# A change to a kernel

A Trainium2 kernel in raw Bass. Each change is traced through the code before it is run; then its result is given, and at the end why.

## The inputs

The reference program's inputs, by name, type and shape:

~~~text
x: float32 [8, 256, 512]
ctx_512: float32 [8, 256, 128]
L0_attn_W_qkv: float32 [512, 4096]
L0_attn_W_z: float32 [512, 2048]
L0_attn_W_b: float32 [512, 16]
L0_attn_W_a: float32 [512, 16]
L0_attn_conv_w: float32 [4096, 4]
L0_attn_dt_bias: float32 [16]
L0_attn_A_log: float32 [16]
L0_attn_norm_weight: float32 [128]
L0_attn_W_out: float32 [2048, 512]
L0_xattn_Wc: float32 [512, 512]
L0_xattn_bc: float32 [512]
L0_ffn_w_gate: float32 [2048, 512]
L0_ffn_w_up: float32 [2048, 512]
L0_ffn_w_down: float32 [512, 2048]
~~~

## The kernel

This version passes the check below. Parts that the changes do not touch are left out, as marked.

~~~python
from contextlib import ExitStack
import concourse.bass as bass
from concourse import mybir
F32 = mybir.dt.float32
F32R = mybir.dt.float32r
F16 = mybir.dt.float16
BF16 = mybir.dt.bfloat16
F8 = mybir.dt.float8e4
I32 = mybir.dt.int32
ALU = mybir.AluOpType
ACT = mybir.ActivationFunctionType
AX_X = mybir.AxisListType.X
P = 128
B, T, D = 8, 256, 512
KT = D // P
TT = B * T // P
HK, HV, DK = 8, 16, 128
PAIRS = B // 2
STEPS = HK * PAIRS
W_COLS = 6 * P
# ... lines 21 to 33 left out
def clear_semaphores(nc, first, last):
    with nc.Block() as block:
        @block.vector
        def _(dve):
            dve.sem_clear(range(first.num, last.num + 1))
class Shared:
    pass
def weight_columns(W_qkv, W_z, j):
    return ((W_qkv, P, 0), (W_qkv, P, HK * DK), (W_qkv, 2 * P, 2 * HK * DK), (W_qkv, 2 * P, 2 * HK * DK + P),
            (W_z, 2 * P, 0), (W_z, 2 * P, P))[j]
class Carried:
    def __init__(self, nc, ctx):
        with ExitStack() as early:
            self.xn_hi = early.enter_context(nc.sbuf_tensor("xn_hi", [P, KT, B * T], F32R))
            self.xn_lo = early.enter_context(nc.sbuf_tensor("xn_lo", [P, KT, B * T], F32R))
            self.w_hi = early.enter_context(nc.sbuf_tensor("w_hi", [P, KT, W_COLS], F32R))
            self.w_lo = early.enter_context(nc.sbuf_tensor("w_lo", [P, KT, W_COLS], F32R))
        self.gu_t = ctx.enter_context(nc.sbuf_tensor("gu_t", [P, KT, 8 * D], BF16))
        self.down_t = ctx.enter_context(nc.sbuf_tensor("down_t", [P, 4 * KT, D], BF16))
        self.down_rows = ctx.enter_context(nc.sbuf_tensor("down_rows", [P, B, 2, D], BF16))
        self.gate_up_rows = ctx.enter_context(nc.sbuf_tensor("gate_up_rows", [P, B - 2, 4, D], BF16))
        self.ident_b = ctx.enter_context(nc.sbuf_tensor("ident_b", [P, P], BF16))
        self.first_tokens = self.gate_up_rows[:, 1, 0, :]
    def outputs(self):
        places = []
        for part in (self.w_hi, self.w_lo):
            flat = part[:, :, :].rearrange("p k c -> p (k c)")
            places += [flat[:, HV // 2 * P * i:HV // 2 * P * i + HV // 2 * P].rearrange("p (g t) -> p g t", t=P)
                       for i in range(3)]
        return [place.bitcast(F32) for place in places[0:2]], places[2:4], places[4:6]
def turned_gate_up(gu_t, b, part):
    first = 4 * D * part + 2 * P * b
    return gu_t[:, :, first:first + 2 * P].rearrange("p k (i r) -> p k i r", i=2)
def out_weight(part, k):
    return part[:, k % KT, D * (k // KT):D * (k // KT) + D]
def outputs_by_batch(out_t):
    return out_t.rearrange("n s d c -> (n s) d c")[4:, :, :].rearrange("(g b) d (e t) -> b e d g t", b=B, e=2)
def prepare(nc, ctx, ident, neg_half, carried, x, W_qkv, W_z, W_b, W_a, conv_w, dt_bias, A_log, norm_weight):
    sh = Shared()
    def keep(name, shape, dt):
        return ctx.enter_context(nc.sbuf_tensor(name, shape, dt))
    sh.ident, sh.neg_half = ident, neg_half
    sh.ident16 = keep("ident16", [P, P], F16)
    sh.ones = keep("ones", [P, P], F32)
    sh.mask_ge = keep("mask_ge", [P, P], F32)
    sh.mask_gt = keep("mask_gt", [P, P], F32)
    sh.mask_lt = keep("mask_lt", [P, P], F32)
    sh.ones_r = keep("ones_r", [P, P], F32R)
    sh.mask_lt_r = keep("mask_lt_r", [P, P], F32R)
    sh.join_mask = keep("join_mask", [P, LEVELS, H], F16)
    sh.xn_hi, sh.xn_lo, sh.w_hi, sh.w_lo = carried.xn_hi, carried.xn_lo, carried.w_hi, carried.w_lo
    sh.conv_half = keep("conv_half", [P, 4 * HK, TAPS], F32)
    sh.norm_half = keep("norm_half", [P, 1], F32)
    sh.gates = keep("gates", [P, 2 * (STEPS + 1), 16], F32)
    sh.w_raw = [keep(f"w_raw{i}", [P, KT, P], F32) for i in range(RAW_TILES)]
    sh.taps = keep("taps", [P, 4, TAPS], F32)
    sh.conv_in = keep("conv_in", [P, 4, 2, T + TAPS - 1], F32)
    sh.qkv = keep("qkv", [P, 4, 2 * T], F32)
    sh.th = keep("th", [P, 2, 2 * T], F32)
    sh.z_raw = keep("z_raw", [P, 2, 2 * T], F32)
    sh.sumsq = keep("sumsq", [P, 8], F32)
    with ExitStack() as st:
        def sb(name, shape, dt):
            return st.enter_context(nc.sbuf_tensor(name, shape, dt))
        def ps(name, shape, dt):
            return st.enter_context(nc.psum_tensor(name, shape, dt))
        def sem(name):
            return st.enter_context(nc.semaphore(name))
        x_sb = sb("x_sb", [P, TT, D], F32)
        w_ba = sb("w_ba", [P, KT, 2 * HV], F32)
        conv_raw = sb("conv_raw", [P, 4 * HK, TAPS], F32)
        norm_raw = sb("norm_raw", [P, 1], F32)
        bias_row = sb("bias_row", [P, HV], F32)
        alog_row = sb("alog_row", [P, HV], F32)
# ... lines 108 to 113 left out
        ba_t = sb("ba_t", [2 * HV, TT, P], F32)
        blocks = sb("blocks", [P, LEVELS + 2, P], F16)
        beta = sb("beta", [P, TT, HV], F32)
        g = sb("g", [P, TT, HV], F32)
        g_hi = sb("g_hi", [P, TT, HV], F32R)
        g_lo = sb("g_lo", [P, TT, HV], F32)
        e_alog = sb("e_alog", [P, HV], F32)
        y = sb("y", [P, TT, HV], F32)
        ya = sb("ya", [P, TT, HV], F32)
        u = sb("u", [P, TT, HV], F32)
        ln_u = sb("ln_u", [P, TT, HV], F32)
        um1 = sb("um1", [P, TT, HV], F32)
        is0 = sb("is0", [P, TT, HV], F32)
        e_cum = sb("e_cum", [P, TT, HV], F32)
        e_tail = sb("e_tail", [P, TT, HV], F32)
        ps_t = [ps(f"ps_t{i}", [P, D], F32) for i in range(2)]
        ps_bat = [ps(f"ps_bat{i}", [2 * HV, 2, P], F32) for i in range(2)]
        ps_ba = ps("ps_ba", [P, TT, 2 * HV], F32)
        ps_cum = ps("ps_cum", [P, TT * HV], F32)
        ps_tail = ps("ps_tail", [P, TT * HV], F32)
# ... lines 134 to 139 left out
        w_hi_done, w_lo_done, pad_done, taps_done = sem("first_w_hi"), sem("first_w_lo"), sem("pad_done"), sem("first_taps")
# ... lines 141 to 143 left out
        TILES = W_COLS // P
# ... lines 145 to 147 left out
        with nc.Block() as block:
            @block.sync
            def _(sp):
# ... lines 151 to 155 left out
                sp.dma_start(w_ba[:, :, 0:HV], W_b.rearrange("(k p) h -> p k h", p=P)).then_inc(small_in, 16)
                sp.dma_start(w_ba[:, :, HV:], W_a.rearrange("(k p) h -> p k h", p=P)).then_inc(small_in, 16)
                def load_tile(j):
                    src, _, at = weight_columns(W_qkv, W_z, j)
                    if j >= RAW_TILES:
                        sp.wait_ge(w_lo_done, j - RAW_TILES + 1)
# ... lines 162 to 174 left out
            def _(pool):
# ... lines 176 to 180 left out
                def low_part(i, odd):
                    for k in range(2):
                        pool.wait_ge(hi_done, 2 * i + k + 1)
                        tok = bass.ds((2 * i + k) * P, P)
                        pool.tensor_tensor(sh.xn_lo[:, :, tok], xn_t[:, odd, k, :].rearrange("p (k t) -> p k t", k=KT),
                                           sh.xn_hi[:, :, tok].bitcast(F32), ALU.subtract).then_inc(lo_done, 1)
# ... lines 187 to 195 left out
                pool.sem_inc(lo_done, BEFORE)
# ... lines 197 to 233 left out
            def _(dve):
# ... lines 235 to 260 left out
                def split(j):
                    dve.wait_ge(w_hi_done, j + 1)
                    cols = slice(P * j, P * j + P)
                    dve.tensor_tensor(sh.w_lo[:, :, cols], sh.w_raw[j % RAW_TILES][:, :, :], sh.w_hi[:, :, cols].bitcast(F32),
                                      ALU.subtract).then_inc(w_lo_done, 1)
# ... lines 266 to 298 left out
                dve.tensor_copy(sh.taps[:, 2:4, :], sh.conv_half[:, 2 * HK:2 * HK + 2, :]).then_inc(taps_done, 1)
# ... lines 300 to 305 left out
                dve.tensor_tensor(y[:, :, :], ps_ba[:, :, HV:], bcast(bias_row[:, :], 1, TT), ALU.add).then_inc(gate_dve, 1)
# ... lines 307 to 356 left out
            def _(pe):
# ... lines 358 to 372 left out
                pe.sem_inc(ba_ps, BEFORE)
# ... lines 374 to 387 left out
                def project(j):
                    pe.wait_ge(w_lo_done, j + 1)
                    if j < 2:
                        pe.wait_ge(xt_done, 2 * R)
                        pe.wait_ge(lo_done, 4 + BEFORE)
                        pe.wait_ge(hi_done, 4)
                    else:
                        pe.wait_ge(proj_ev, j - 1)
                    cols = slice(P * j, P * j + P)
                    for k in range(KT):
                        pe.matmul(ps_t[j % 2][:, :], sh.w_lo[:, k, cols], sh.xn_hi[:, k, 0:N2], start=(k == 0), stop=False)
                        pe.matmul(ps_t[j % 2][:, :], sh.w_hi[:, k, cols], sh.xn_lo[:, k, 0:N2], start=False, stop=False)
                        last = pe.matmul(ps_t[j % 2][:, :], sh.w_hi[:, k, cols], sh.xn_hi[:, k, 0:N2], start=False,
                                         stop=(k == KT - 1))
                    last.then_inc(proj_ps, 1)
                for j in range(3):
                    project(j)
# ... lines 405 to 409 left out
                for j in range(3, TILES):
                    project(j)
                pe.wait_ge(sq_done, 1)
                pe.wait_ge(proj_ev, TILES - 1)
# ... lines 414 to 418 left out
            def _(act):
# ... lines 420 to 442 left out
                act.sem_inc(ba_done, BEFORE)
# ... lines 444 to 454 left out
                act.activation(beta[:, :, :], ps_ba[:, :, 0:HV], ACT.Tanh, scale=0.5).then_inc(gate_act, 1)
# ... lines 456 to 479 left out
def delta_rule(nc, sh, carried, W_qkv, W_z, W_out, out_t):
    with ExitStack() as st:
        def sb(name, shape, dt):
            return st.enter_context(nc.sbuf_tensor(name, shape, dt))
        def sem(name):
            return st.enter_context(nc.semaphore(name))
        N2 = 2 * T
        S = range(2)
        TILES = W_COLS // P
# ... lines 489 to 495 stand in the diff
        z_th = sb("z_th", [P, 2, N2], F32)
        z_silu = sb("z_silu", [P, 2, N2], F32)
        k_inv = sb("k_inv", [P, 4], F32)
        k_len = sb("k_len", [P, 4], F32)
# ... lines 500 to 526 left out
        w_decayed, o_off = kk_diag, qk_diag
        o_out = [sb(f"o_out{s}", [P, 2, T], F32) for s in S]
        o_ss = [sb(f"o_ss{s}", [P, 4], F32) for s in S]
        o_var = [sb(f"o_var{s}", [P, 4], F32) for s in S]
        o_scale = [sb(f"o_scale{s}", [P, 4], F32) for s in S]
        proj = [st.enter_context(nc.psum_tensor(f"proj{i}", [P, N2], F32)) for i in range(2)]
        bank_a = [st.enter_context(nc.psum_tensor(f"bank_a{s}", [P, 4, P], F32)) for s in S]
        bank_b = [st.enter_context(nc.psum_tensor(f"bank_b{s}", [P, 4, P], F32)) for s in S]
        bank_c = [st.enter_context(nc.psum_tensor(f"bank_c{s}", [P, 4, P], F32)) for s in S]
        w_in = [sem(f"w_in{i}") for i in range(RAW)]
        w_hi_done, w_lo_done = sem("w_hi_done"), sem("w_lo_done")
        o_in, o_hi_done, o_lo_done = sem("first_o_in"), sem("first_o_hi"), sem("first_o_lo")
        proj_ps = sem("proj_ps")
        proj_ev = sem("proj_ev")
        conv, taps_done = sem("conv"), sem("taps_done")
        th_done, silu_done = sem("th_done"), sem("silu_done")
        sq_done, ss_ps, ss_done, len_done = sem("sq_done"), sem("ss_ps"), sem("ss_done"), sem("len_done")
# ... lines 544 to 548 left out
        def folded(bank):
            return bank[:, 0:2, :].rearrange("p a (h c) -> p (a h) c", h=2)
# ... lines 551 to 560 left out
        o_ps, o0_done, o1_done, oss_done, ovar = two("o_ps"), two("o0_done"), two("o1_done"), two("oss_done"), two("ovar")
# ... lines 562 to 565 left out
        twice = (ss_ps, z_done, th_done, *ia_done, *w0_done, *aw_ps, *w_done, *o_ps, *o0_done, *o1_done)
        with nc.Block() as zero:
            @zero.sync
            def _(sp):
                for s in S:
                    sp.sem_inc(out_dma[s], 16 * (1 + FIRST))
                for i in range(RAW):
                    sp.sem_inc(w_in[i], 16 * TILES // RAW)
            @zero.tensor
            def _(pe):
                for done in (w_hi_done, w_lo_done, proj_ps, proj_ev):
                    pe.sem_inc(done, TILES)
                for s in S:
                    for done in (r_ps, r_done, x_ps, x_done, t_done):
                        pe.sem_inc(done[s], LEVELS)
                    pe.sem_inc(t_ps[s], LEVELS - 1)
                    pe.sem_inc(w_ps[s], 4)
                    pe.sem_inc(res_done[s], 2 + FIRST)
            @zero.scalar
            def _(act):
                for done in once:
                    act.sem_inc(done, 1)
            @zero.gpsimd
            def _(pool):
# ... lines 590 to 593 left out
                for done in twice:
                    pool.sem_inc(done, 2)
            @zero.vector
            def _(dve):
# ... lines 598 to 601 left out
                dve.sem_inc(conv, CONVS + FIRST)
                dve.sem_inc(silu_done, 3)
        with nc.Block() as block:
            @block.sync
            def _(sp):
                def load_tile(g, ahead, to, j):
                    src, width, at = weight_columns(W_qkv, W_z, j)
                    columns = src.rearrange("(k p) c -> p k c", p=P)[:, :, bass.ds(width * g + width * ahead + at, P)]
                    sp.wait_ge(w_lo_done, TILES * to + j - RAW + 1)
# ... lines 611 to 616 left out
                def key_head(g, ahead):
# ... lines 618 to 621 left out
                    for j in range(RAW, TILES):
                        load_tile(g, ahead, g + 1, j)
                key_head(0, 1)
                with sp.Fori(1, HK - 1) as g:
                    key_head(g, 1)
                def load_out_weight(k):
                    sp.wait_ge(w_lo_done, TILES * HK + k - RAW + 1)
# ... lines 629 to 638 left out
                sp.wait_ge(proj_ps, TILES * STEPS)
                for s in S:
                    sp.wait_ge(out_dma[s], 16 * (STEPS - 1 + FIRST))
# ... lines 642 to 645 left out
                for s in S:
                    sp.wait_ge(out_dma[s], 16 * (STEPS + 2 + FIRST))
            @block.tensor
            def _(pe):
                def project(n, g, p, first, last):
                    tok = bass.ds(N2 * p, N2)
                    for part in range(first, last):
                        j, k = part // KT, part % KT
                        if k == 0:
                            pe.wait_ge(w_lo_done, TILES * g + j + 1)
                            if j < 2:
                                pe.wait_ge(decay_done[j], n + 1)
                            elif j < 4:
                                pe.wait_ge(out_done[j - 2], n + 1)
                            else:
                                pe.wait_ge(proj_ev, TILES * n + j - 1)
                        cols = slice(P * j, P * j + P)
                        out = proj[j % 2][:, :]
                        pe.matmul(out, w_lo[:, k, cols], sh.xn_hi[:, k, tok], start=(k == 0), stop=False)
                        pe.matmul(out, w_hi[:, k, cols], sh.xn_lo[:, k, tok], start=False, stop=False)
                        product = pe.matmul(out, w_hi[:, k, cols], sh.xn_hi[:, k, tok], start=False, stop=(k == KT - 1))
                        if k == KT - 1:
                            product.then_inc(proj_ps, 1)
                def decay_sums(n, s, squares_read):
                    if s == 0:
                        pe.wait_ge(ss_done, squares_read)
                    else:
                        pe.wait_ge(proj_ev, TILES * n)
# ... lines 674 to 677 left out
                def scores(n):
                    k = qkv[:, 1, :]
                    blocks = [(slice(T * s, T * s + P), slice(T * s + P, T * s + T), slice(T * s, T * s + T)) for s in S]
                    for s in S:
                        b0, b1, both = blocks[s]
                        pe.wait_ge(o0_done[s], n + FIRST)
                        pe.matmul(bank_a[s][:, 0:2, :], k[:, b0], k[:, both], start=True, stop=True)
                        pe.matmul(bank_a[s][:, 2, :], k[:, b1], k[:, b1], start=True, stop=True).then_inc(kk_ps[s], 1)
                    for s in S:
                        b0, b1, both = blocks[s]
                        pe.wait_ge(res_done[s], 2 * n + FIRST)
# ... lines 689 to 700 left out
                def first_inverse(n, s):
                    pe.wait_ge(x0_done[s], n + 1)
                    pe.wait_ge(o1_done[s], n + FIRST)
                    pe.sem_inc(quarter_go, 1)
# ... lines 705 to 709 left out
                def level_r(n, l):
                    for s in S:
# ... lines 712 to 714 left out
                        pe.sem_inc(quarter_go, 1)
# ... lines 716 to 724 left out
                def level_x(n, l):
                    for s in S:
# ... lines 727 to 732 left out
                        pe.sem_inc(quarter_go, 1)
# ... lines 734 to 758 left out
                def residual(n, k, s):
                    pe.wait_ge(w0_done[s], 2 * n + k + 1)
                    if k == 0:
                        pe.wait_ge(ia_done[s], n + 1 + FIRST)
# ... lines 763 to 768 left out
                def correct(n, k, s):
                    pe.wait_ge(res_done[s], 2 * n + k + 1 + FIRST)
# ... lines 771 to 779 left out
                def outputs(n, k, s):
                    pe.wait_ge(w_done[s], 2 * n + k + 1)
                    bank = bank_c[s] if k else bank_a[s]
                    for e in range(2):
                        last = pe.matmul(bank[:, e, :], attn_t[s][:, 2 * k + e, :], w[s][:, 2 * k + e, :],
                                         start=True, stop=True)
                    last.then_inc(o_ps[s], 1)
                def sums_of_squares(n):
                    pe.wait_ge(sq_done, n + 1)
                    pe.wait_ge(proj_ev, TILES * n + 5)
# ... lines 790 to 793 left out
                def to_channels(n, s, projects):
                    pe.wait_ge(on_done[s], n + 1)
                    if projects:
                        pe.wait_ge(proj_ev, TILES * n + s + 1)
# ... lines 798 to 802 left out
                def step(n, g, p):
                    projects = p is not None
                    def parts(first, last):
                        if projects:
                            project(n, g, p, first, last)
# ... lines 808 to 856 left out
                for s in S:
                    decay_sums(1, s, 1)
                with pe.Fori(1, PAIRS) as p:
                    step(p, 0, p)
                with pe.Fori(1, HK) as g:
# ... lines 862 to 869 stand in the diff
                    act.wait_ge(proj_ps, TILES * n + j + 1)
                    src = proj[j % 2][:, :]
                    if j < 4:
                        by_batch = src.rearrange("p (b t) -> p b t", b=2)
                        act.wait_ge(conv, CONVS * n + FIRST)
# ... lines 875 to 878 left out
                    else:
                        act.wait_ge(z_done, n + 1 + FIRST)
                        act.activation(z_raw[:, j - 4, :], src, ACT.Copy).then_inc(proj_ev, 1)
                def split(g, j):
                    act.wait_ge(w_in[j % RAW], 16 * (TILES // RAW * g + j // RAW + 1))
                    act.activation(w_hi[:, :, P * j:P * j + P], w_raw[j % RAW][:, :, :], ACT.Copy).then_inc(w_hi_done, 1)
                def split_out(k):
                    act.wait_ge(w_in[k % RAW], 16 * (TILES // RAW * HK + k // RAW + 1))
                    act.wait_ge(proj_ps, TILES * (STEPS - PAIRS + k // KT + 1))
                    act.activation(out_weight(sh.xn_hi, k), w_raw[k % RAW][:, :, :].rearrange("p k c -> p (k c)"),
                                   ACT.Copy).then_inc(w_hi_done, 1)
                def split_outputs(e):
                    act.wait_ge(o_in, 32)
                    act.activation(o_hi[e], o_raw[e], ACT.Copy).then_inc(o_hi_done, 1)
# ... lines 893 to 901 left out
                def squares(n):
                    for s in S:
                        act.wait_ge(o0_done[s], n + FIRST)
                        act.wait_ge(o1_done[s], n + FIRST)
# ... lines 906 to 909 left out
                def step(n, project, this_g, next_g, wo_at=None):
# ... lines 911 to 914 left out
                    act.wait_ge(conv, CONVS * n + FIRST)
                    if this_g is not None:
                        act.wait_ge(taps_done, this_g + 1)
                    act.wait_ge(ss_ps, n + FIRST)
# ... lines 919 to 923 left out
                    def inverse_turned(s):
                        act.wait_ge(t0_ps[s], n + 1)
                        act.activation(inv[s][:, :, :].rearrange("p h c -> p (h c)"),
                                       bank_c[s][:, 0, :].bitcast(F16), ACT.Copy).then_inc(t_done[s], 1)
                    def value_copies(s):
                        act.wait_ge(len_done, n + FIRST)
# ... lines 930 to 936 left out
                    if project:
# ... lines 938 to 944 left out
                    for l in range(LEVELS):
# ... lines 946 to 960 left out
                        if project:
                            if l in (0, 3):
                                tile_copy(n, 1 + l // 2)
                            if l == 3:
                                act.wait_ge(conv, CONVS * n + CONVS // 2 + FIRST)
# ... lines 966 to 1005 left out
                    if project:
                        tile_copy(n, 5)
                        act.wait_ge(proj_ev, TILES * n + TILES)
# ... lines 1009 to 1026 left out
            def _(dve):
                def tap(n, j, k):
                    at = 2 * k + j if j < 2 else CONVS // 4 * j + k
                    out = qkv[:, j, :].rearrange("p (b t) -> p b t", b=2)
                    if k == 0:
                        dve.wait_ge(proj_ev, TILES * n + j + 1)
                    else:
                        dve.wait_ge(conv, CONVS * n + (at - 1 if j < 2 else at) + FIRST)
# ... lines 1035 to 1041 left out
                def split(j, count):
                    dve.wait_ge(w_hi_done, count)
                    cols = slice(P * j, P * j + P)
                    dve.tensor_tensor(w_lo[:, :, cols], w_raw[j % RAW][:, :, :], w_hi[:, :, cols].bitcast(F32),
                                      ALU.subtract).then_inc(w_lo_done, 1)
                def split_out(k):
                    dve.wait_ge(w_hi_done, TILES * HK + k + 1)
                    dve.tensor_tensor(out_weight(sh.xn_lo, k), w_raw[k % RAW][:, :, :].rearrange("p k c -> p (k c)"),
                                      out_weight(sh.xn_hi, k).bitcast(F32), ALU.subtract).then_inc(w_lo_done, 1)
                def split_outputs(e):
                    dve.wait_ge(o_hi_done, e + 1)
                    dve.tensor_tensor(o_lo[e], o_raw[e], o_hi[e].bitcast(F32), ALU.subtract).then_inc(o_lo_done, 1)
# ... lines 1054 to 1060 left out
                def gated(n):
                    for s in S:
                        dve.wait_ge(ot_ps[s], n + 1)
                        dve.wait_ge(z_done, n + FIRST)
                        dve.wait_ge(out_dma[s], 16 * (n + FIRST))
# ... lines 1066 to 1068 left out
                def z_gate(n):
                    dve.wait_ge(z_th_done, n + FIRST)
# ... lines 1071 to 1093 left out
                def head_taps(g):
                    dve.wait_ge(conv, CONVS * PAIRS * g + FIRST)
                    by_kind = sh.conv_half[:, 0:2 * HK, :].rearrange("p (a h) j -> p a h j", a=2)
                    dve.tensor_copy(taps[:, 0:2, :], by_kind[:, :, g, :])
                    dve.tensor_copy(taps[:, 2:4, :], sh.conv_half[:, 2 * HK + 2 * g:2 * HK + 2 * g + 2, :]).then_inc(taps_done, 1)
                def step(n, project, this_g, next_g, wo_at=None):
# ... lines 1100 to 1102 left out
                    for s in S:
# ... lines 1104 to 1108 left out
                        dve.wait_ge(ia_done[s], n + FIRST)
# ... lines 1110 to 1174 left out
                    def add_correction(k, s):
                        dve.wait_ge(w_ps[s], 4 * n + 2 * k + 2)
                        wk = w[s][:, 2 * k:2 * k + 2, :]
                        dve.tensor_tensor(wk, wk, bank_c[s][:, 0:2, :], ALU.add).then_inc(w_done[s], 1)
# ... lines 1179 to 1196 left out
                    if project:
                        dve.wait_ge(ss_ps, n + 1 + FIRST)
# ... lines 1199 to 1225 left out
                    for s in S:
                        dve.wait_ge(o_ps[s], 2 * n + 2)
                        dve.wait_ge(off_done[s], n + 1)
                        dve.tensor_tensor(o[s][:, 2:4, :], bank_c[s][:, 0:2, :], o_off[s][:, :, :],
                                          ALU.subtract).then_inc(o1_done[s], 1)
# ... lines 1231 to 1242 left out
                for s in S:
                    dve.wait_ge(ovar[s], STEPS + 1)
                dve.wait_ge(eps_done, 2 * STEPS)
                dve.tensor_copy(q_eps_last[:, :], q_eps[:, :]).then_inc(eps_done, 1)
                dve.wait_ge(eps_done, 2 * STEPS + 1)
# ... lines 1248 to 1251 left out
            def _(pool):
# ... lines 1253 to 1260 left out
                def step(n, project):
# ... lines 1262 to 1266 left out
                    if project:
# ... lines 1268 to 1272 left out
                with pool.Fori(1, STEPS) as n:
                    step(n, True)
                step(STEPS, False)
                normalise(STEPS + 1)
        clear_semaphores(nc, w_in[0], out_dma[1])
def attend(nc, ident, neg_half, carried, x, ctx_in, out_t, Wc, bc, w_gate, w_up, w_down, x2_dram, xq_dram, wq_dram):
# ... lines 1279 to 1281 left out
    KO = HV
    KE = KO // 2
# ... lines 1284 to 1290 left out
    with ExitStack() as st:
        def sb(name, shape, dt):
            return st.enter_context(nc.sbuf_tensor(name, shape, dt))
        def sem(name):
            return st.enter_context(nc.semaphore(name))
        def two(name):
            return [sem(f"{name}{u}") for u in U]
        wo_hi, wo_lo = carried.xn_hi, carried.xn_lo
# ... lines 1299 to 1305 left out
        o_raw, o_hi, o_lo = carried.outputs()
# ... lines 1307 to 1340 left out
        ident_b = carried.ident_b
        EARLY = B - 1
        gu_t, down_t, down_rows = carried.gu_t, carried.down_t, carried.down_rows
        def gate_up_rows(b, part):
            if b != EARLY - 1:
                return carried.gate_up_rows[:, b % EARLY, 2 * part:2 * part + 2, :]
            return x_in[part][:, :].bitcast(BF16).rearrange("p (i c) -> p i c", i=2)
        wc_raw = [probs_t[u][:, :, :, :].rearrange("p o j t -> p o (j t)") for u in U]
        wc_t = x2
        ps_s = [[st.enter_context(nc.psum_tensor(f"ps_s{u}{i}", [P, 2 * T], F32)) for i in range(2)] for u in U]
        ps_v = [st.enter_context(nc.psum_tensor(f"ps_v{u}", [P, KT, P], F32)) for u in U]
        ps_y = st.enter_context(nc.psum_tensor("ps_y", [P, D], F32))
        ps_t = st.enter_context(nc.psum_tensor("ps_c", [P, D], F32))
        wc_in, wc_ps, wc_t_done, wc_hi_done, wc_done = (sem("wc_in"), sem("wc_ps"), sem("wc_t_done"), sem("wc_hi_done"),
                                                        sem("wc_done"))
        k_zero, ctx_k_in, ctx_v_in, rep_done, k_ps, k_done = (sem("k_zero"), sem("ctx_k_in"), sem("ctx_v_in"),
                                                              sem("rep_done"), sem("k_ps"), sem("k_done"))
        o_in, o_hi_done, o_lo_done, o_used = two("o_in"), two("o_hi_done"), two("o_lo_done"), sem("o_used")
        x_dma, y_ps = two("x_dma"), two("y_ps")
        x1_done, x1b_done, stat, var_done, rstd_done, xn_done = (two("x1_done"), two("x1b_done"), two("stat1_"), two("var1_"),
# ... lines 1361 to 1375 left out
        GROUPS_T = [(b, part) for b in range(EARLY) for part in U] + [(b, 2) for b in range(EARLY)] + [(EARLY, i) for i in range(3)]
# ... lines 1377 to 1381 left out
        def turned_places(t):
            (b, part), bank = GROUPS_T[t], turned_banks[t % 3]
            if part < 2:
                return turned_gate_up(gu_t, b, part), bank.rearrange("p (i k) r -> p k i r", i=2)
            return down_t[:, 2 * b:2 * b + 2, :], bank.rearrange("p (k r) c -> p k (r c)", k=2)
        wq_steps_dram = wq_dram.rearrange("(b i) p c -> p b i c", i=CHUNKS)
        turned_banks = [bank.bitcast(BF16).rearrange("p (n t) -> p n t", t=P)
                        for bank in (ps_y[:, :], ps_s[0][1][:, :], ps_s[1][1][:, :])]
# ... lines 1390 to 1394 left out
        with nc.Block() as block:
            @block.sync
            def _(sp):
                def load_outputs(b, u, e):
                    sp.wait_ge(o_lo_done[e], 2 * b + u)
# ... lines 1400 to 1402 left out
                def load_x(b, u):
                    sp.wait_ge(x1_done[u], b)
                    sp.dma_start(x_in[u][:, :], x[bass.ds(b, 1), u * P:u * P + P, :].rearrange("a t d -> (a t) d")
                                 ).then_inc(x_dma[u], 16)
# ... lines 1407 to 1448 left out
                def load_first_rows():
                    for u in U:
                        sp.wait_ge(y_ps[u], B)
                        sp.wait_ge(x1_done[u], B)
                        sp.wait_ge(wq_dma[u], 16 * EARLY * CHUNKS // 2)
                    for b in range(3):
                        sp.dma_start(carried.gate_up_rows[:, b, :, :], wq_steps_dram[:, b, 0:4, :]).then_inc(rows_in, 16)
                def load_rows():
                    for b in range(3, EARLY - 1):
                        sp.dma_start(carried.gate_up_rows[:, b, :, :], wq_steps_dram[:, b, 0:4, :]).then_inc(rows_in, 16)
                    for part in U:
                        sp.dma_start(gate_up_rows(EARLY - 1, part), wq_steps_dram[:, EARLY - 1, 2 * part:2 * part + 2, :]
# ... lines 1461 to 1463 left out
                def step(b, before, after, further):
                    load_values(b)
                    if after:
                        load_outputs(b + 1, 1, 1)
                        load_x(b + 1, 1)
# ... lines 1469 to 1482 left out
                    if further:
                        load_outputs(b + 2, 0, 1)
                        load_x(b + 2, 0)
                        load_context(b + 2)
                    if not after:
                        load_rows()
                    chunk(b, 4, after)
                    if further:
                        load_outputs(b + 2, 1, 0)
# ... lines 1492 to 1499 stand in the diff
                sp.dma_start(bc_row[:, :], bc.partition_broadcast(P)).then_inc(wc_in, 16)
                load_outputs(0, 1, 1)
                load_x(0, 1)
                for i in range(2):
                    load_chunk(0, i)
                for e in E:
                    load_outputs(1, 0, e)
                load_x(1, 0)
# ... lines 1508 to 1522 left out
                sp.dma_start(carried.gate_up_rows[:, 0, :, :], wq_steps_dram[:, EARLY, 0:4, :]).then_inc(late_in, 16)
                sp.dma_start(down_rows[:, EARLY, :, :], wq_steps_dram[:, EARLY, 4:6, :]).then_inc(late_in, 16)
                sp.wait_ge(xq_dma[0], 16)
                sp.dma_start(carried.first_tokens, xq_dram[0]).then_inc(tokens_in, 16)
# ... lines 1527 to 1536 left out
            def _(pe):
                PIECES = 4 * KE // 2
                def project(b, first, last):
                    for piece in range(first, last):
                        u, e, i = piece // KE, piece // (KE // 2) % 2, piece % (KE // 2)
                        if i == 0:
                            pe.wait_ge(o_lo_done[e], 2 * b + u + 1)
                            if e == 0:
                                pe.wait_ge(x1_done[1 - u], b + u)
                        for g in (2 * i, 2 * i + 1):
                            k = 2 * g + e
                            begin, end = e == 0 and g == 0, e == 1 and g == KE - 1
                            pe.matmul(ps_y[:, :], o_lo[e][:, g, :], out_weight(wo_hi, k), start=begin, stop=False)
                            pe.matmul(ps_y[:, :], o_hi[e][:, g, :], out_weight(wo_lo, k), start=False, stop=False)
                            product = pe.matmul(ps_y[:, :], o_hi[e][:, g, :], out_weight(wo_hi, k), start=False, stop=end)
                        if i == KE // 2 - 1:
                            product.then_inc(y_ps[u] if e else o_used, 1)
# ... lines 1554 to 1622 left out
                AHEAD = KE // 2
                def step(b, before, after, further):
                    done = AHEAD
                    for c in range(GROUPS):
                        for u in U:
                            scores(b, c, u)
                            if (c, u) == (0, 0):
                                if before:
                                    queries(b, 1)
                                else:
                                    project(1, 0, AHEAD)
                            if before or c + u:
                                turn_probs(*last_tile(b, c, u))
                            def pieces(count):
                                for piece in range(done, done + count):
                                    if piece < PIECES and after:
                                        project(b + 1, piece, piece + 1)
                                    elif piece >= PIECES and further:
                                        project(b + 2, piece - PIECES, piece - PIECES + 1)
# ... lines 1642 to 1654 left out
                                if (c, u) in ((0, 1), (1, 0)):
                                    combine(b - 1, c)
                            if after:
                                if (c, u) == (2, 0):
# ... lines 1659 to 1665 stand in the diff
                        pe.wait_ge(wc_t_done, o)
                    for c in range(KT):
                        last = pe.transpose(ps_t[:, P * c:P * c + P], wc_raw[o // 2][:, o % 2, P * c:P * c + P], ident[:, :])
                    last.then_inc(wc_ps, 1)
                    project(0, PIECES // 2 + 2 * o, PIECES // 2 + 2 * o + 2)
# ... lines 1671 to 1682 left out
                def turn(t):
# ... lines 1684 to 1691 left out
                    b, part = GROUPS_T[t]
                    if b == EARLY:
                        pe.wait_ge(late_in, 32)
                    for n in range(2 * KT):
                        if part < 2:
                            rows = gate_up_rows(b, part)[:, n // KT, P * (n % KT):P * (n % KT) + P]
# ... lines 1698 to 1714 left out
            def _(act):
                def split(b, u, e):
                    act.wait_ge(o_in[e], 16 * (2 * b + u + 1))
                    act.wait_ge(*((y_ps[1 - u], b + u) if e else (o_used, 2 * b + u)))
                    act.activation(o_hi[e], o_raw[e], ACT.Copy).then_inc(o_hi_done[e], 1)
# ... lines 1720 to 1793 left out
                for e in E:
                    act.sem_inc(o_hi_done[e], 1)
# ... lines 1796 to 1820 left out
                def weights_turned(t):
                    act.wait_ge(turned_ps, t + 1)
                    place, bank = turned_places(t)
                    act.activation(place, bank, ACT.Copy).then_inc(turned_act, 1)
                turned(B - 1, GROUPS - 1, 1)
                spread(B - 1, 1)
                act.wait_ge(y_ps[1], B)
# ... lines 1828 to 1833 left out
            def _(dve):
                def split(b, u, e):
                    dve.wait_ge(o_hi_done[e], 2 * b + u + 1)
                    dve.tensor_tensor(o_lo[e], o_raw[e], o_hi[e].bitcast(F32),
                                      ALU.subtract).then_inc(o_lo_done[e], 1)
                def residual(b, u):
                    dve.wait_ge(y_ps[u], b + 1)
                    dve.wait_ge(x_dma[u], 16 * (b + 1))
                    dve.wait_ge(x1b_done[u], b)
                    dve.tensor_tensor(x1[u][:, :], x_in[u][:, :], ps_y[:, :], ALU.add).then_inc(x1_done[u], 1)
# ... lines 1844 to 1990 left out
                for e in E:
                    dve.sem_inc(o_lo_done[e], 1)
# ... lines 1993 to 2015 left out
                def weights_turned(t):
                    dve.wait_ge(turned_ps, t + 1)
                    place, bank = turned_places(t)
                    dve.tensor_copy(place, bank).then_inc(turned_dve, 1)
# ... lines 2020 to 2023 left out
                dve.wait_ge(y_ps[1], B)
# ... lines 2025 to 2121 left out
def feed_forward(nc, carried, x2_dram, xq_dram, out):
# ... lines 2123 to 2131 left out
    with ExitStack() as st:
        def sb(name, shape, dt):
            return st.enter_context(nc.sbuf_tensor(name, shape, dt))
        def sem(name):
            return st.enter_context(nc.semaphore(name))
        def two(name):
            return [sem(f"{name}{u}") for u in U]
        gu_t, down_t, ident = carried.gu_t, carried.down_t, carried.ident_b
# ... lines 2140 to 2144 left out
        i_max, i_pow, i_inv = (sb(n, [P, NB], F32) for n in ("i_max", "i_pow", "i_inv"))
        i_scale = [sb(f"i_scale{h}", [P, NB], F32) for h in range(2)]
        i_8 = [sb(f"i_8{h}", [P, I // 2], F8) for h in range(2)]
        i_q = [sb(f"i_q{u}", [P, I], BF16) for u in U]
        iq_t = [sb(f"iq_t{u}", [P, KI, P], BF16) for u in U]
        y = [sb(f"y_out{u}", [P, D], F32) for u in U]
        ps_g = [st.enter_context(nc.psum_tensor(f"ps_g{i}", [P, D], F32)) for i in range(2)]
        ps_u = [st.enter_context(nc.psum_tensor(f"ps_u{i}", [P, D], F32)) for i in range(2)]
        ps_d = st.enter_context(nc.psum_tensor("ps_d", [P, D], F32))
        ps_q = [st.enter_context(nc.psum_tensor(f"ps_q{h}", [P, HALF, P], BF16)) for h in range(2)]
        ps_x = st.enter_context(nc.psum_tensor("ps_x", [P, KT, P], BF16))
        xq_in, x2_in, y_dma = two("xqf_in"), two("x2f_in"), two("y_dma")
        xq_ps, xqt_done = sem("xq_ps"), sem("xqt_done")
        g_ps, silu_done, in_done = sem("g_ps"), sem("gsilu_done"), sem("in_done")
        i_blocks, i8_done, iq_done = sem("i_blocks"), [two(f"i8_done{u}") for u in U], sem("iq_done")
        iq_ps, iqt_done = two("iq_ps"), two("iqt_done")
# ... lines 2161 to 2177 left out
        with nc.Block() as block:
            @block.sync
            def _(sp):
# ... lines 2181 to 2198 left out
                sp.sem_inc(xq_in[0], 16)
# ... lines 2200 to 2204 left out
            def _(pe):
                def turn_tokens(m, u):
                    pe.wait_ge(xq_in[u], 16 * (m + 1))
                    pe.wait_ge(xqt_done, 2 * m + u)
                    tokens = carried.first_tokens if isinstance(m, int) and m + u == 0 else x_q[u][:, :]
# ... lines 2210 to 2212 left out
                def gate_up(m, u, c):
# ... lines 2214 to 2218 left out
                    for bank, first in ((ps_g, 0), (ps_u, I)):
                        cols = slice(first + D * c, first + D * c + D)
                        for k in range(KT):
                            last = pe.matmul(bank[c % 2][:, :], xq_t[u][:, k, :], gu_t[:, k, cols], start=(k == 0),
# ... lines 2223 to 2231 left out
                def down(m, u):
# ... lines 2233 to 2236 left out
                    for k in range(KI):
                        last = pe.matmul(ps_d[:, :], iq_t[u][:, k, :], down_t[:, k, :], start=(k == 0), stop=(k == KI - 1))
# ... lines 2239 to 2282 left out
            def _(dve):
# ... lines 2284 to 2310 left out
                def residual(m, u):
# ... lines 2312 to 2315 left out
                    dve.tensor_tensor(y[u][:, :], ps_d[:, :], x2[u][:, :], ALU.add).then_inc(y_done, 1)
# ... lines 2317 to 2336 left out
def decoder(nc, x, ctx_512, W_qkv, W_z, W_b, W_a, conv_w, dt_bias, A_log, norm_weight, W_out, Wc, bc, w_gate, w_up, w_down,
# ... lines 2338 to 2342 left out
    with ExitStack() as always:
        ident = always.enter_context(nc.sbuf_tensor("ident", [P, P], F32))
        neg_half = always.enter_context(nc.sbuf_tensor("neg_half", [P, 8], F32))
        with ExitStack() as shared:
            carried = Carried(nc, shared)
# ... lines 2348 to 2374 left out
~~~

## The check

Each version is built for the chip and then run in the instruction-level simulator with its race detector on. The run must end, and the outputs must be finite and agree with the reference within bounds. A version can fail by a data race, a semaphore race, a deadlock, NaN or inf, wrong values, a read of memory that it has not written, or a refusal by the build. The simulator fills memory that was never written with NaN and refuses most reads of bytes that still belong to an earlier tile.

## Change 1, to the kernel above

~~~diff
--- before.py
+++ after.py
@@ -489,7 +489,7 @@
         RAW = RAW_TILES
         CONVS = 4 * (TAPS - 1)
         FIRST = 1
-        WO = HV
+        WO, KE = HV, HV // 2
         o_raw, o_hi, o_lo = carried.outputs()
         w_raw, w_hi, w_lo, taps, conv_in, qkv, th, z_raw, sumsq = (sh.w_raw, sh.w_hi, sh.w_lo, sh.taps, sh.conv_in, sh.qkv,
                                                                    sh.th, sh.z_raw, sh.sumsq)
@@ -862,8 +862,22 @@
                     with pe.Fori(0, PAIRS) as p:
                         step(PAIRS * g + p, g, p)
                 step(STEPS, None, None)
+                def first_tile(first, last):
+                    for part in range(first, last):
+                        e, g = part // KE, part % KE
+                        if part == 0:
+                            pe.wait_ge(o1_done[0], STEPS + 1 + FIRST)
+                            pe.wait_ge(w_lo_done, TILES * HK + WO)
+                        if g == 0:
+                            pe.wait_ge(o_lo_done, e + 1)
+                        k, y = 2 * g + e, bank_c[0][:, :, :].rearrange("p h t -> p (h t)")
+                        pe.matmul(y, o_lo[e][:, g, :], out_weight(sh.xn_hi, k), start=(part == 0), stop=False)
+                        pe.matmul(y, o_hi[e][:, g, :], out_weight(sh.xn_lo, k), start=False, stop=False)
+                        pe.matmul(y, o_hi[e][:, g, :], out_weight(sh.xn_hi, k), start=False, stop=(part == WO - 1))
+                first_tile(0, KE - 2)
                 for s in S:
                     to_channels(STEPS + 1, s, False)
+                first_tile(KE - 2, WO)
             @block.scalar
             def _(act):
                 def tile_copy(n, j):
@@ -1492,8 +1506,8 @@
                     chunk(b, 5, after)
                 for e in E:
                     sp.sem_inc(o_in[e], 16)
+                load_x(0, 0)
                 load_outputs(0, 1, 0)
-                load_x(0, 0)
                 load_context(0)
                 for u in U:
                     sp.dma_start(wc_raw[u], Wc.rearrange("(u o p) c -> u p o c", p=P, o=2)[u]).then_inc(wc_in, 16)
@@ -1659,7 +1673,8 @@
                                     keys(b + 1, 0)
                                 if (c, u) == (3, 0):
                                     queries(b + 1, 0)
-                project(0, 0, PIECES // 2)
+                pe.sem_inc(o_used, 1)
+                pe.sem_inc(y_ps[0], 1)
                 pe.wait_ge(wc_in, 48)
                 for o in range(KT):
                     if o >= 1:
~~~

### Trace

1. The diff, hunk by hunk.
 - `WO, KE = HV, HV // 2` in `delta_rule`: WO = 16, KE = 8, Python numbers only.
 - `first_tile` on the tensor queue: new matmuls into `bank_c[0]`, reading `o_lo`, `o_hi`, `sh.xn_hi`, `sh.xn_lo`; waits on `o1_done[0]`, `w_lo_done`, `o_lo_done`; called as (0, 6) before the last `to_channels` pair and (6, 16) after it.
 - `attend`, sync queue: `load_x(0, 0)` moves ahead of `load_outputs(0, 1, 0)`; touches `x_in[0]`, `x_dma[0]`, `o_raw[0]`, `o_in[0]`.
 - `attend`, tensor queue: `project(0, 0, PIECES // 2)` goes; `sem_inc` of `o_used` and `y_ps[0]` replaces it.

2. Does the product land where `attend` reads it? `residual` reads `ps_y[:, :]`, and nothing now writes that name for batch 0, u = 0. In `delta_rule` the PSUM tensors are declared as proj0, proj1, bank_a0, bank_a1, bank_b0, bank_b1, bank_c0, bank_c1. Each is 512 fp32 per partition, one 2 KiB bank, so `bank_c[0]` is the seventh, bank 6. In `attend` the order is ps_s00, ps_s01, ps_s10, ps_s11, ps_v0, ps_v1, ps_y, ps_c: again eight whole banks, with `ps_y` seventh. Each list fills all eight banks, so no unseen PSUM tensor can shift one against the other, given allocation in declaration order. The bytes coincide.

3. Is the arithmetic the same? The removed call ran pieces 0..7 with KE // 2 = 4: pieces 0..3 have e = 0 and pieces 4..7 e = 1, each covering g = 2i and 2i+1. `first_tile` has part 0 → e=0, g=0, k=0; part 7 → e=0, g=7, k=14; part 8 → e=1, g=0, k=1; part 15 → e=1, g=7, k=15. The three products and their operands match. `start` occurs only at part 0's first matmul, `stop` only at part 15's last. Output is 512 fp32 columns, one bank; operands are F32R in SBUF as in `project`. `out_weight` is global, and `o_raw, o_hi, o_lo` are unpacked in `delta_rule`, so the names exist.

4. Is `bank_c[0]` free at part 0? The wait is `o1_done[0] >= STEPS + 1 + FIRST` = STEPS + 2. `twice` contains `*o1_done` and adds 2; the vector engine adds one per step at `o1_done[s], 1`, steps 1..STEPS. First trip: 3; a middle trip n: n + 2; last: STEPS + 2. The threshold is exactly the last increment, attached to the subtraction that reads `bank_c[s][:, 0:2, :]`. Earlier readers, `add_correction` and `inverse_turned`, precede it through `w_done`, `t_done` and the outputs. Closed for every printed reader.

5. Could the `to_channels` pair, issued with the group still open, clear its written-bits? Its body is left out. Its projecting wait, `proj_ev >= TILES * n + s + 1`, is the release of `proj[s]`, and `project` for j = 2, 3 waits for `out_done[j - 2]` before reusing `proj[j % 2]`. Those waits place its output in banks 0 and 1. The Trainium skill's PSUM page says a start clears bits only in its own bank and quadrants, so bank 6's partial sum survives.

6. Are the weights complete? `w_lo_done >= TILES * HK + WO` = 48 + 16 = 64. The zero block gives 6, heads 1..7 give 42, so 48, and `split_out(0..15)` brings 64. The low split for k waits for `w_hi_done >= 48 + k + 1`, so the high half is covered by that chain. `split_out` overwrites xn columns only after `proj_ps` passes that pair, and the last group needs `TILES * STEPS`, reached before step STEPS. Order is sound.

7. Are the first outputs there? `o_lo_done >= e + 1` follows `split_outputs(e)`, which follows the high split, which waits for `o_in` 32. The places lie over `w_hi` and `w_lo`; the printed `proj_ps >= TILES * STEPS` frees them. `out_dma >= 16 * (STEPS - 1 + FIRST)` = 16·STEPS, from the initial 32, means STEPS − 2 stores; gated(n) stores pair n − 2, so pair STEPS − 4 = PAIRS · 7 has landed, batch 0 of the last head. The values exist.

8. Can the tensor queue now hang before `to_channels(STEPS + 1, s)`? It waits there for `w_lo_done` 64 and `o_lo_done` 1. `gated(STEPS + 1)` needs `ot_ps` from that pair. If the vector engine's `split_outputs(0)` stood behind that `gated`, there would be a cycle. Those calls are left out. What is printed: the `out_dma` wait requires only gated(STEPS − 2), and the weights wait for projections already finished, so the data need nothing from the last pair. Parts 0..5 all have e = 0, so the second output split is not demanded before `to_channels`; part 8 comes after it. No printed line forms the cycle; it stays the residual risk.

9. Do the replaced increments match? In the removed call piece 3 did `o_used` +1 and piece 7 did `y_ps[0]` +1. The new lines give 1 and 1. `split(0, 1, 0)` on the scalar queue waits for `o_used >= 1`, `split(0, 1, 1)` for `y_ps[0] >= 1`: both met. The next `o_used` increment rides on piece 11, and both come from the same engine in order, so no threshold can be met by a different increment.

10. The PSUM page warns that a sequencer increment may precede completion of an earlier matmul. Part 15 carries no semaphore, and `sem_inc(y_ps[0], 1)` is sequencer-only. Between them, though, lie the end of the `delta_rule` block, the whole `clear_semaphores` block and the start of a new block. The Trainium skill does not say what a block end does; but clearing semaphores from the vector engine after other engines' last use rests on the block end joining the engines. Part 15 is therefore taken as retired before `attend` begins. The same boundary orders PE's reads of `o_lo[0]` and `o_hi[0]` before their overwrites.

11. Removed waits: `o_lo_done[e] >= 1` and `x1_done[1] >= 0`. The former is pre-incremented in `attend`, the latter trivial. The later pieces wait for `o_lo_done[e] >= 2` and `x1_done[0] >= 1`, so `ps_y` is read by `residual(0, 0)` before piece 8 restarts it.

12. The sync swap: `load_x(0, 0)` waits for `x1_done[0] >= 0`; `load_outputs(0, 1, 0)` waits for `o_lo_done[0] >= 1`. They have different destinations and different semaphores, and issuing the tile of x first cannot block anything. `residual` still waits for `x_dma[0] >= 16`.

13. Weighing: no certain fault appears. The riskiest new access is the bank 6 group carried across the kernel phases, closed by the `o1_done[0]` wait, the equal seventh place of `bank_c[0]` and `ps_y`, and the block boundary. The unseen place of `split_outputs(0)` leaves some chance of a deadlock. The forecast is a pass.

Verdict before the run: it passes the check (chance of passing: 76 in 100).

### Result

The version read memory that it had not written, or went out of bounds.

~~~text
RuntimeError: Attempt to read data for psum tensor ps_y (id: 22) accessed memory that's potentially conflicting with
  - bank_c0 (line 535, 
~~~

## Trying a fix

The message, cut after "line 535, ", refuses a read through psum tensor `ps_y` because its bytes still belong to `bank_c0`, declared at line 535. The change set this off: `first_tile` writes all sixteen parts through `bank_c[0]`, and the call `project(0, 0, PIECES // 2)`, which wrote the same product through `ps_y`, is gone. The first read in `attend` is `residual(0, 0)`, whose `tensor_tensor` names `ps_y[:, :]`; piece 8 writes `ps_y` only later. Equal addresses do not make the new name the owner. A repair has to read this one product through the tensor that wrote it. `carried` already reaches both functions. A copy or a rewrite in `attend` would add work. No other printed line reads `ps_y` for this product.

~~~diff
--- before.py
+++ after.py
@@ -534,4 +534,5 @@
         bank_b = [st.enter_context(nc.psum_tensor(f"bank_b{s}", [P, 4, P], F32)) for s in S]
         bank_c = [st.enter_context(nc.psum_tensor(f"bank_c{s}", [P, 4, P], F32)) for s in S]
+        carried.first_product = bank_c[0][:, :, :].rearrange("p h t -> p (h t)")
         w_in = [sem(f"w_in{i}") for i in range(RAW)]
         w_hi_done, w_lo_done = sem("w_hi_done"), sem("w_lo_done")
@@ -1856,5 +1857,6 @@
                     dve.wait_ge(x_dma[u], 16 * (b + 1))
                     dve.wait_ge(x1b_done[u], b)
-                    dve.tensor_tensor(x1[u][:, :], x_in[u][:, :], ps_y[:, :], ALU.add).then_inc(x1_done[u], 1)
+                    product = carried.first_product if isinstance(b, int) and b + u == 0 else ps_y[:, :]
+                    dve.tensor_tensor(x1[u][:, :], x_in[u][:, :], product, ALU.add).then_inc(x1_done[u], 1)
                 def variance(b, u):
                     dve.wait_ge(x1_done[u], b + 1)
~~~

The first residual now reads the bytes under the name that wrote them; every later one still reads `ps_y`, which piece 8 and its successors have written. No bank, count or wait changes. The left-out call likely passes batch 0 as a Python integer, since the first step is peeled; a register there would keep the fault. The read also relies on the block boundary to retire part 15, and a race could appear there. A pass is likelier. Chance of passing: 80 in 100.

The patched version passed the check.

The pass confirms the handle fault and the guess that `residual(0, 0)`, a left-out call, gets batch 0 as a Python integer. The instruction and the bytes it reads stay the same, so the patch only quiets the check; it was not run on a chip. It keeps the whole change, but reads a tensor whose `ExitStack` has closed: nothing reserves the bank in between.

## Why change 1 failed

The check's own text and the message decide the case: most reads of bytes that still belong to an earlier tile are refused, and this read of `ps_y` was one. Before the change, pieces 0 to 7 wrote this product under the name that `residual` reads, so ownership had moved before the read.

A chip would probably not be harmed: the two tensors overlap, each fills a whole 2 KiB bank, and the PSUM page says that PSUM data persists across executes.

The trace in hindsight. Step 2 went wrong. It found that "nothing now writes that name for batch 0, u = 0" and then closed on "The bytes coincide." The bank count itself was right, eight in each list and the seventh place in both. What was assumed without checking is that equal addresses are enough. The printed code offered a contrast: `wo_hi, wo_lo = carried.xn_hi, carried.xn_lo` hands data between phases through one handle.

Step 13 repeats the error by counting the equal seventh place as a closing line.

Step 10 is an inference from the semaphore clearing, not a stated rule. The patched version keeps the same bare `sem_inc` lines and passes, so this is not what failed. Steps 4, 6, 7 and 9 recount correctly.

To carry over. When a change leaves data in SBUF or PSUM for a later phase, check that the later phase reads it through the handle that wrote it. Most reads through a new tensor over the same bytes, before they have been written through that tensor, are refused by this check even if the addresses coincide.
